# A change to a kernel

A Trainium2 kernel in Tile for eight cores. Each change is traced through the code before it is run; then its result is given, and at the end why.

## The inputs

From the reference program:

~~~python
kernel_name = 'mk_seq_preln_d1_jaxref_r8_a8774b'
~~~

The reference program's inputs, by name, type and shape, before any split over the cores:

~~~text
L0_attn_x: bfloat16 [16, 512, 128]
L0_attn_delta: bfloat16 [128, 16, 1]
L0_attn_alpha: bfloat16 [128, 16, 1]
L0_attn_beta: bfloat16 [128, 16, 1]
L0_attn_gamma: bfloat16 [128, 16]
L0_attn_omega: bfloat16 [128]
L0_ffn_wqkv: bfloat16 [2, 128, 1536]
L0_ffn_q_scale: bfloat16 [2, 64]
L0_ffn_k_scale: bfloat16 [2, 64]
L0_ffn_wo: bfloat16 [2, 512, 128]
L0_ffn_ln_g: bfloat16 [2, 128]
L0_ffn_ln_b: bfloat16 [2, 128]
L0_ffn_w1: bfloat16 [2, 128, 682]
L0_ffn_b1: bfloat16 [2, 682]
L0_ffn_w2: bfloat16 [2, 341, 128]
L0_ffn_b2: bfloat16 [2, 128]
~~~

## The kernel

This version passes the check below. Parts that the changes do not touch are left out, as marked.

~~~python
import numpy as np
import ml_dtypes
import concourse.bass as bass
from concourse import mybir
F = mybir.dt.float32
B = mybir.dt.bfloat16
ACT = mybir.ActivationFunctionType
ALU = mybir.AluOpType
AX = mybir.AxisListType
NEG = -1.0e30
def input_shard_spec():
    return {"L0_attn_x": (("core_a", "core_b", "hbm"), None, None)}
def _consts():
    p = np.arange(128)
    c = {}
    eye = np.eye(128, dtype=np.float32)
    c["ident"] = eye
    c["mdl"] = (p[:, None] % 16 == np.arange(16)[None, :]).astype(np.float32)
    c["cmat"] = eye - 1.0 / 128
    c["oned"] = np.full((128, 128), 1.0 / 128, np.float32)
    R = np.zeros((128, 128), np.float32)
    for h in range(2):
        for d in range(32):
            R[h * 64 + d, h * 64 + d + 32] = -1.0
            R[h * 64 + d + 32, h * 64 + d] = 1.0
    c["rott"] = R.T.copy()
    ssel = np.zeros((128, 4, 32), np.float32)
    for k in range(4):
        ssel[:64, k, 2 * k] = 1
        ssel[64:, k, 2 * k + 1] = 1
    c["ssel"] = ssel.reshape(128, -1)
    q = np.arange(64)
    key = np.arange(128)
    m = np.where((key[None, :] - 64 > q[:, None]) | (key[None, :] < q[:, None]), NEG, 0.0)
    m0 = np.where(key[None, :] < 64, NEG, m)
    c["masks"] = np.concatenate([m, m], 0)
    c["masks0"] = np.concatenate([m0, m], 0)
    mtv = np.zeros((128, 10, 128), np.float32)
    for v in range(10):
        w, pr = (v // 2, v % 2) if v < 8 else (0, v - 8)
        mtv[:64, v] = m if v < 8 else m0
        mtv[64 + 8 * w + 4 * pr:64 + 8 * w + 4 * pr + 4, v] = 1
    c["mtv"] = mtv.reshape(128, -1)
    rr0 = np.zeros((128, 8, 64), np.float32)
    rr0[:64] = np.eye(64)[:, None, :]
    rr0 = rr0.reshape(128, 4, 128)
    for r in range(32):
        rr0[64 + r, r % 4] = 1
    c["rr0"] = rr0.reshape(128, -1)
    half = np.arange(0, 64, 2, dtype=np.float64)
    inv = 1.0 / 10000.0 ** (half / 64)
    t = np.arange(1024, dtype=np.float64)[:512]
    fr = inv[:, None] * t[None, :]
    base = (half + 0.4 * 64) / (1.4 * 64)
    sc = base[:, None] ** ((t[None, :] - 256) / 32.0)
    rep = lambda a: np.concatenate([a] * 4, 0)
    tabs = [np.cos(fr) * sc * 8, np.sin(fr) * sc * 8, np.cos(fr) / sc, np.sin(fr) / sc]
    c["tabs"] = np.stack([rep(a) for a in tabs], 1).reshape(128, -1)
    small = {}
    small["ident32"] = eye
    small["msel"] = (p[:, None] // 16 == np.arange(8)[None, :]).astype(np.float32)
    ar = np.arange(8)
    small["mjt"] = (ar[None, :, None] - (p // 16)[:, None, None] == ar[None, None, :]).astype(np.float32).reshape(128, 64)
    small["tau"] = np.tile(ar, (128, 1)).astype(np.float32)
    small["jp1"] = np.tile(np.arange(1, 9), (128, 1)).astype(np.float32)
    small["j7"] = (7 - p // 16)[:, None].astype(np.float32)
    small["l20"] = np.full((128, 1), 20 * np.log(2.0), np.float32)
    small["eps"] = np.full((128, 1), 1e-5, np.float32)
    return c, small
def _pack(d, dtype):
    off, parts, o = {}, [], 0
    for k, v in d.items():
        off[k] = (o, v.shape[1])
        parts.append(v)
        o += v.shape[1]
    return off, np.concatenate(parts, 1).astype(dtype)
def kernel(tc, ins, outs):
    nc = tc.nc
    V, A, G, T = nc.vector, nc.scalar, nc.gpsimd, nc.tensor
    with (
        tc.sbuf_pool(name="const", bufs=1) as cp,
        tc.psum_pool(name="ps", bufs=1) as pp,
        nc.allow_low_precision(reason="bf16 activations"),
    ):
        _body(tc, nc, V, A, G, T, cp, pp, ins, outs)
def _body(tc, nc, V, A, G, T, cp, pp, ins, outs):
    emx = tc.sbuf_pool(name="ema", bufs=1)
    wk = emx.__enter__()
    cb, cs = _consts()
    boff = {}
    bparts = []
    for ci, keys in enumerate((("ident", "mdl"), ("rott", "ssel", "tabs"), ("rr0", "masks", "masks0", "mtv", "cmat", "oned"))):
        off, dat = _pack({k: cb[k] for k in keys}, ml_dtypes.bfloat16)
        boff.update({k: (ci,) + v for k, v in off.items()})
        bparts.append(dat)
# ... lines 96 to 106 stand in the diff
    par = cp.tile([128, 65], B, name="par")
    for i, nm in enumerate(["delta", "alpha", "beta"]):
        nc.scalar.dma_start(out=par[:, 16 * i:16 * i + 16], in_=ins["L0_attn_" + nm][:, :, :].rearrange("d n o -> d (n o)"))
    nc.scalar.dma_start(out=par[:, 48:64], in_=ins["L0_attn_gamma"][:, :])
    nc.scalar.dma_start(out=par[:, 64:65], in_=ins["L0_attn_omega"][:].unsqueeze(1))
    A.preload_act_table_set("natural_log_exp_and_others")
    sm = cp.tile([128, sdat.shape[1]], F, name="sm")
    nc.sync.dma_start(out=sm[:], in_=sdram[:, :])
    cbt = []
    for i, dat in enumerate(bparts):
        cbt.append(cp.tile([128, dat.shape[1]], B, name=f"cbt{i}"))
    def load_cb(i):
        nc.sync.dma_start(out=cbt[i][:], in_=nc.inline_tensor(bparts[i], name=f"cbf{i}")[:, :])
    load_cb(0)
    wqkv = [cp.tile([128, 1536], B, name=f"wqkv{l}") for l in range(2)]
    wo = [cp.tile([128, 4, 128], B, name=f"wo{l}") for l in range(2)]
    w1 = [cp.tile([128, 682], B, name=f"w1{l}") for l in range(2)]
    w2 = [cp.tile([128, 3, 128], B, name=f"w2{l}") for l in range(2)]
    def load_w(l):
        nc.sync.dma_start(out=wo[l][:], in_=ins["L0_ffn_wo"][l, :, :].rearrange("(k p) d -> p k d", p=128))
        nc.sync.dma_start(out=w1[l][:], in_=ins["L0_ffn_w1"][l, :, :])
        nc.sync.dma_start(out=w2[l][:, 0:2, :], in_=ins["L0_ffn_w2"][l, 0:256, :].rearrange("(k p) d -> p k d", p=128))
        nc.sync.dma_start(out=w2[l][0:85, 2, :], in_=ins["L0_ffn_w2"][l, 256:341, :])
    load_cb(1)
    nc.sync.dma_start(out=wqkv[0][:], in_=ins["L0_ffn_wqkv"][0, :, :])
    rows = cp.tile([22, 128], B, name="rows")
    G.memset(rows[:], 0.0)
    nc.sync.dma_start(out=rows[0:2, :].rearrange("l (h d) -> l h d", h=2), in_=ins["L0_ffn_q_scale"][:, :].unsqueeze(1).broadcast_to([2, 2, 64]))
    nc.sync.dma_start(out=rows[2:4, :].rearrange("l (h d) -> l h d", h=2), in_=ins["L0_ffn_k_scale"][:, :].unsqueeze(1).broadcast_to([2, 2, 64]))
    nc.sync.dma_start(out=rows[4:6, :], in_=ins["L0_ffn_ln_g"][:, :])
    nc.sync.dma_start(out=rows[6:8, :], in_=ins["L0_ffn_ln_b"][:, :])
    nc.sync.dma_start(out=rows[8:10, :], in_=ins["L0_ffn_b2"][:, :])
    b1v = ins["L0_ffn_b1"][:, :].rearrange("l (a c) -> (l a) c", a=2)
    for q in range(4):
        nc.sync.dma_start(out=rows[10 + 3 * q:12 + 3 * q, :], in_=b1v[q, 0:256].rearrange("(k p) -> k p", k=2))
    for q in range(4):
        nc.sync.dma_start(out=rows[12 + 3 * q:13 + 3 * q, 0:85], in_=b1v[q:q + 1, 256:341])
    load_cb(2)
    load_w(0)
    nc.sync.dma_start(out=wqkv[1][:], in_=ins["L0_ffn_wqkv"][1, :, :])
    load_w(1)
    def CB(k):
        i, o, n = boff[k]
        return cbt[i][:, o:o + n]
    def CS(k):
        o, n = soff[k]
        return sm[:, o:o + n]
    ident = CB("ident")
    mdl = CB("mdl")
    def ln_tok(src, dst, tag, act_js):
        st = wk.tile([128, 8, 6], F, name="st" + tag)
        mv = wk.tile([128, 8, 2], F, name="mv" + tag)
        rs = wk.tile([128, 8], F, name="rs" + tag)
        for j in range(8):
            V.bn_stats(st[:, j, :], src[:, j, :])
        for j in range(8):
            V.bn_aggr(mv[:, j, :], st[:, j, :])
        A.activation(rs[:], mv[:, :, 1], ACT.Ln, bias=CS("eps"))
        A.activation(rs[:], rs[:], ACT.Exp, scale=-0.5)
        nb = wk.tile([128, 8], F, name="nb" + tag)
        V.scalar_tensor_tensor(nb[:], mv[:, :, 0], -1.0, rs[:], op0=ALU.mult, op1=ALU.mult)
        for j in range(8):
            v = src[:, j, :].rearrange("p (g d) -> p g d", g=8)
            if j in act_js:
                A.activation(dst(j), v, ACT.Identity, scale=rs[:, j:j + 1], bias=nb[:, j:j + 1])
            else:
                V.tensor_scalar(dst(j), v, mv[:, j, 0:1], rs[:, j:j + 1], op0=ALU.subtract, op1=ALU.mult)
    xnj = wk.tile([128, 8, 8, 16], B, name="xnj")
    ln_tok(xt, lambda j: xnj[:, :, j, :], "a", (1, 4, 7))
    ups = one(B, 1024)
    for g in range(8):
        T.transpose(ups[:, 128 * g:128 * g + 128], xnj[:, g, :, :].rearrange("p j d -> p (j d)"), ident)
    sg = wk.tile([128, 32], F, name="sg")
    V.tensor_scalar_max(sg[:], par[:, 0:32], -87.0)
    A.activation(sg[:], sg[:], ACT.Exp, scale=-1.0)
    V.tensor_scalar(sg[:], sg[:], 1.0, None, op0=ALU.add)
    V.reciprocal(sg[:], sg[:])
    rh = wk.tile([128, 2, 16], F, name="rh")
    qt = wk.tile([128, 16], F, name="qt")
    V.tensor_tensor(qt[:], sg[:, 0:16], sg[:, 16:32], op=ALU.mult)
    V.tensor_scalar(qt[:], qt[:], -1.0, 1.0, op0=ALU.mult, op1=ALU.add)
    A.activation(rh[:, 0, :], qt[:], ACT.Ln)
    V.tensor_tensor(rh[:, 1, :], par[:, 32:48], par[:, 48:64], op=ALU.mult)
    V.scalar_tensor_tensor(rh[:, 1, :], rh[:, 1, :], 0.25, sg[:, 0:16], op0=ALU.mult, op1=ALU.mult)
    sel = wk.tile([128, 8, 8, 16], B, name="sel")
    G.tensor_copy(sel[:], ident.rearrange("p (g d) -> p g d", g=8).unsqueeze(2).broadcast_to([128, 8, 8, 16]))
    mexp = wk.tile([128, 16, 128], B, name="mexp")
    G.tensor_copy(mexp[:], mdl.unsqueeze(2).broadcast_to([128, 16, 128]))
    def spread(dst, src, n, nm):
# ... lines 196 to 199 left out
        for g in range(8):
            w = sel[:, g, :, :].rearrange("p j d -> p (j d)")
            T.matmul(dst[:, g, :], w, hi[:], start=True, stop=False)
            T.matmul(dst[:, g, :], w, lo[:], start=False, stop=True)
    gpt = one()
    gp3 = gpt[:, 0:256].rearrange("p (g n) -> p g n", g=8)
    spread(gp3, rh[:].rearrange("p a n -> p (a n)"), 32, "a")
    e1 = wk.tile([128, 8, 8, 2], B, name="e1")
    A.activation(e1[:].rearrange("p e g h -> p g h e"), gp3[:, :, 0:16].rearrange("p g (h e) -> p g h e", h=2), ACT.Exp, scale=CS("j7"))
    U = wk.tile([128, 8, 128], B, name="U")
    A.activation(U[:].rearrange("p g c -> p (g c)"), ups[:], ACT.Copy)
    selt = wk.tile([128, 2, 16, 8], F, name="selt")
    lcs = wk.tile([128, 2, 16], F, name="lcs")
    for i in range(2):
        V.tensor_tensor(selt[:, i, :, :].rearrange("p (g h) e -> p g h e", h=2),
                        gp3[:, :, 16 * i:16 * i + 16].rearrange("p g (h e) -> p g h e", h=2),
                        CS("msel").unsqueeze(1).unsqueeze(1).broadcast_to([128, 8, 2, 8]), op=ALU.mult)
    V.reduce_sum(lcs[:].rearrange("p a b -> p (a b)"), selt[:].rearrange("p a b c -> p (a b) c"), axis=AX.X)
    q8 = wk.tile([128, 16], F, name="q8")
    A.activation(q8[:], lcs[:, 0, :], ACT.Exp, scale=8.0)
    D0 = wk.tile([128, 16, 2, 64], F, name="D0")
    for i in range(2):
        A.activation(D0[:, 8 * i:8 * i + 8, :, :].rearrange("p g b c -> p g (b c)"), q8[:, 8 * i:8 * i + 8].unsqueeze(2).broadcast_to([128, 8, 128]), ACT.Copy)
        G.memset(D0[:, 8 * i:8 * i + 8, :, 0:1], 0.0)
    W1 = wk.tile([128, 8, 16, 16], B, name="W1")
    V.tensor_tensor(W1[:], e1[:].rearrange("p e g h -> p e (g h)").unsqueeze(2).broadcast_to([128, 8, 16, 16]),
                    mexp[:, :, 0:16].unsqueeze(1).broadcast_to([128, 8, 16, 16]), op=ALU.mult)
    H = wk.tile([128, 2056], B, name="H")
    G.memset(H[:, 0:1], 0.0)
    sps = []
    for half in range(2):
        sp = [sb(), sb()]
        for i in range(8):
            gn = half * 8 + i
            T.matmul(sp[i // 4][:, (i % 4) * 128:(i % 4) * 128 + 128], W1[:, :, :, gn].rearrange("p e d -> p (e d)"), U[:, gn // 2, :], start=True, stop=True)
        sps.append(sp)
    kx = wk.tile([128, 8, 16], F, name="kx")
    G.tensor_tensor(kx[:], rh[:, 0, :].unsqueeze(1).broadcast_to([128, 8, 16]), CS("tau").unsqueeze(2).broadcast_to([128, 8, 16]), op=ALU.mult)
    A.activation(kx[:], kx[:], ACT.Exp)
    G.tensor_tensor(kx[:], kx[:], rh[:, 1, :].unsqueeze(1).broadcast_to([128, 8, 16]), op=ALU.mult)
    kl = wk.tile([128, 8], F, name="kl")
    V.reduce_sum(kl[:], kx[:], axis=AX.X)
    V.tensor_tensor(kl[:, 0:1], kl[:, 0:1], par[:, 64:65], op=ALU.add)
    e2 = wk.tile([128, 16, 8], F, name="e2")
    V.tensor_tensor(e2[:], lcs[:, 0, :].unsqueeze(2).broadcast_to([128, 16, 8]), CS("jp1").unsqueeze(1).broadcast_to([128, 16, 8]), op=ALU.mult)
    A.activation(e2[:], e2[:], ACT.Exp)
    e2b = wk.tile([128, 16, 8], B, name="e2b")
    V.tensor_tensor(e2b[:], e2[:], lcs[:, 1, :].unsqueeze(2).broadcast_to([128, 16, 8]), op=ALU.mult)
    k3p = one()
    k3v = k3p[:, 0:64].rearrange("p (g t) -> p g t", g=8)
    spread(k3v, kl[:], 8, "b")
    def scan(half):
        for q in range(2):
            o = half * 1024 + q * 512
            V.tensor_tensor_scan(H[:, 1 + o:1 + o + 512], D0[:].rearrange("p g b c -> p (g b c)")[:, o:o + 512],
                                 sps[half][q][:], 0.0, op0=ALU.mult, op1=ALU.add)
    scan(0)
    W2 = wk.tile([128, 16, 128], B, name="W2")
    k3m = wk.tile([128, 8, 8, 8], F, name="k3m")
    k3 = wk.tile([128, 64], B, name="k3")
    W3 = wk.tile([128, 16, 64], B, name="W3")
    V.tensor_tensor(k3m[:], k3v.unsqueeze(2).broadcast_to([128, 8, 8, 8]), CS("mjt").rearrange("p (j t) -> p j t", j=8).unsqueeze(1).broadcast_to([128, 8, 8, 8]), op=ALU.mult)
    V.reduce_sum(k3[:], k3m[:].rearrange("p g j t -> p (g j) t"), axis=AX.X)
    V.tensor_tensor(W3[:], k3[:].unsqueeze(1).broadcast_to([128, 16, 64]), mexp[:, :, 0:64], op=ALU.mult)
    V.tensor_tensor(W2[:], e2b[:].rearrange("p a j -> p (a j)").unsqueeze(1).broadcast_to([128, 16, 128]), mexp[:], op=ALU.mult)
    scan(1)
    G.memset(H[:, 0:1024].rearrange("p (a c) -> p a c", c=64)[:, :, 0:1], 0.0)
    G.memset(H[:, 1024:2048].rearrange("p (a c) -> p a c", c=64)[:, :, 0:1], 0.0)
    yp = [sb(), sb()]
    x1 = cp.tile([128, 8, 128], F, name="x1")
    for hf in range(2):
        for g in range(4 * hf, 4 * hf + 4):
            o = yp[g // 4][:, (g % 4) * 128:(g % 4) * 128 + 128]
            T.matmul(o, U[:, g, :], W3[:, :, 8 * g:8 * g + 8].rearrange("p d j -> p j d"), start=True, stop=False)
            for nh in range(2):
                gn = 2 * g + nh
                T.matmul(o, H[:, gn * 128:gn * 128 + 128], W2[:, :, 8 * gn:8 * gn + 8].rearrange("p d j -> p j d"), start=False, stop=nh == 1)
        V.tensor_tensor(x1[:].rearrange("p j (g d) -> p g j d", g=8)[:, 4 * hf:4 * hf + 4],
                        yp[hf][:].rearrange("p (g j d) -> p g j d", g=4, j=8),
                        xt[:].rearrange("p j (g d) -> p g j d", g=8)[:, 4 * hf:4 * hf + 4], op=ALU.add)
    tp_ = one(B, 1024)
    T.transpose(tp_[:, 0:22], rows[:], ident[0:22, 0:22])
    cf = cp.tile([128, 22], F, name="cf")
    V.tensor_copy(cf[:], tp_[:, 0:22])
    lbb = cp.tile([128, 2], B, name="lbb")
    V.tensor_copy(lbb[:], tp_[:, 6:8])
    tabs, w1f, w1c, b1f = [], [], [], []
# ... lines 287 to 298 stand in the diff
            T.matmul(wc[:, 0:341], CB("cmat"), w1f[l][:, 341 * hf:341 * hf + 341], start=True, stop=True)
            V.tensor_copy(w1c[l][:, 341 * hf:341 * hf + 341], wc[:, 0:341])
        bp = one()
        for ag in range(2):
            for k in range(3):
                n = 128 if k < 2 else 85
                o = 341 * ag + 128 * k
# ... lines 306 to 312 stand in the diff
    for j in range(8):
        T.transpose(xps[:, 128 * j:128 * j + 128], x2[:, j, :], ident)
    X = cp.tile([128, 1024], F, name="X")
    for b in range(2):
        A.activation(X[:, 512 * b:512 * b + 512].rearrange("p (c j) -> p j c", j=8), xps[:].rearrange("p (j c) -> p j c", j=8)[:, :, 64 * b:64 * b + 64], ACT.Copy)
    emx.__exit__(None, None, None)
# ... lines 319 to 328 stand in the diff
        G.memset(va[:, :, :, 64:65], 1.0)
        G.memset(vb[0:64, 0, :, :], 0.0)
        G.memset(kf[:, :, 0:64], 0.0)
        VA.append(va); VB.append(vb); KF.append(kf)
    osb = cp.tile([128, 1024], B, name="osb")
    HA, HF = [], []
    for b in range(2):
        for lst, nm in ((HA, "ha"), (HF, "hf")):
            t = wk.tile([128, 512], B, name=f"{nm}{b}")
            G.memset(t[64:128, 0:1], 0.0)
            lst.append(t)
    def shift_in(b, h):
# ... lines 341 to 504 stand in the diff
            T.matmul(gp_[0:n, :], w1c[l][:, 341 + 128 * k:341 + 128 * k + n], hn[:], start=True, stop=True)
# ... lines 506 to 527 stand in the diff
                o = op[j // 4][64 * b:64 * b + 64, (j % 4) * 128:(j % 4) * 128 + 128]
                T.matmul(o, xc_[:, j::8], ident, start=True, stop=False)
                for k in range(3):
                    n = 128 if k < 2 else 85
                    T.matmul(o, gt[0:n, k, j::8], w2[l][0:n, k, :], start=False, stop=k == 2)
# ... lines 533 to 569 stand in the diff
~~~

## The check

Each version is built for the chip and then run in the instruction-level simulator with its race detector on. The run must end, and the outputs must be finite and agree with the reference within bounds. A version can fail by a data race, a semaphore race, a deadlock, NaN or inf, wrong values, a read of memory that it has not written, or a refusal by the build. The simulator fills memory that was never written with NaN and refuses most reads of bytes that still belong to an earlier tile. Tile gives a tile its slot at its first write; tiles of one tag take their slots in the order in which the code first writes them, while other ready work may be reordered; a deadlock over slots is found when the kernel is built. The race detector takes semaphore waits and drains, with what follows from them, as order. Queue order serves between TensorE's matmuls and transposes, except in the row-tile case below; on another engine it does not order a compute instruction's write after an earlier compute instruction's read, whatever the distance. It also counts as data races, when nothing orders them, two engines on one PSUM bank and 32-partition quadrant, reads included; two matmuls from different row tiles of one tiling mode into one bank and quadrant; and two Pool instructions in which different Q7 cores both read or both write the same 16 partitions, the cores being counted from each operand's start partition. A wait on an engine's compute instruction covers its earlier compute instructions. Most reads of SBUF or PSUM bytes last written under another tensor's name are refused, padding included.

## Change 1, to the kernel above

~~~diff
--- before.py
+++ after.py
@@ -96,11 +96,12 @@
     soff, sdat = _pack(cs, np.float32)
     sdram = nc.inline_tensor(sdat, name="cf32")
     def one(dt=F, n=512):
-        return pp.tile([128, n], dt, tag="one", bufs=3, name="one")
+        return pp.tile([128, n], dt, tag="one", bufs=4, name="one")
     def sb():
         return pp.tile([128, 512], F, tag="sb", bufs=4, name="sb")
     E = mybir.EngineType
-    msx = tc.manual_schedule(engines={E.Activation})
+    MS = {E.Activation}
+    msx = tc.manual_schedule(engines=MS)
     msx.__enter__()
     xt = wk.tile([128, 8, 128], B, name="xt")
     nc.sync.dma_start(out=xt[:], in_=ins["L0_attn_x"][:, :, :].rearrange("b (c j) d -> (b c) j d", j=8))
@@ -287,12 +288,12 @@
     for l in range(2):
         tabs.append(cp.tile([128, 4, 512], B, name=f"tb{l}"))
         w1c.append(cp.tile([128, 682], B, name=f"w1c{l}"))
-        w1f.append(cp.tile([128, 682], B, name=f"w1f{l}"))
+        w1f.append(None)
         b1f.append(cp.tile([128, 6], F, name=f"b1f{l}"))
-    def mktab(l):
-        for i in range(4):
+    def mktab(l, i):
             V.tensor_scalar(tabs[l][:, i, :], CB("tabs")[:, 512 * i:512 * i + 512], cf[:, l + 2 * (i // 2):l + 2 * (i // 2) + 1], None, op0=ALU.mult)
     def mkw1(l):
+        w1f[l] = cp.tile([128, 682], B, name="w1f")
         V.tensor_scalar(w1f[l][:], w1[l][:], cf[:, 4 + l:5 + l], None, op0=ALU.mult)
         for hf in range(2):
             wc = one()
@@ -306,7 +307,8 @@
                 T.matmul(bp[0:n, 3 * ag + k:3 * ag + k + 1], w1[l][:, o:o + n], lbb[:, l:l + 1], start=True, stop=True)
         for (lo, hi, c0, c1) in [(0, 128, 0, 2), (0, 128, 3, 5), (0, 85, 2, 3), (0, 85, 5, 6)]:
             V.tensor_tensor(b1f[l][lo:hi, c0:c1], bp[lo:hi, c0:c1], cf[lo:hi, 10 + 6 * l + c0:10 + 6 * l + c1], op=ALU.add)
-    mktab(0)
+    for i in range(4):
+        mktab(0, i)
     x2 = wk.tile([128, 8, 128], B, name="x2")
     ln_tok(x1, lambda j: x2[:, j, :].rearrange("p (g d) -> p g d", g=8), "b", (1, 4, 7))
     xps = one(B, 1024)
@@ -319,10 +321,11 @@
     wkx = tc.sbuf_pool(name="work", bufs=1, reuse_waits="tile")
     wk = wkx.__enter__()
     Rr, VA, VB, KF = [], [], [], []
-    for b in range(2):
-        t = cp.tile([96, 512], B, name=f"Rr{b}")
+    for i in range(4):
+        t = cp.tile([80, 512], B, name=f"Rr{i}")
         G.tensor_copy(t[0:64, :], CB("rr0")[0:64, :])
         Rr.append(t)
+    for b in range(2):
         va = cp.tile([128, 4, 8, 65], B, name=f"VA{b}")
         vb = cp.tile([128, 4, 8, 65], B, name=f"VB{b}")
         kf = cp.tile([128, 4, 576], B, name=f"KF{b}")
@@ -341,164 +344,164 @@
         xb = X[:, 512 * b:512 * b + 512]
         G.tensor_copy(h[0:64, :], xb[0:64, :])
         A.activation(h[64:128, 1:512], xb[64:128, 0:511], ACT.Copy)
-    def attn(l, b):
-        h = HA[b]
-        shift_in(b, h)
-        va, vb, kf, rr = VA[b], VB[b], KF[b], Rr[b]
-        tb = tabs[l]
-        rab = wk.tile([128, 8, 2, 512], B, name=f"rab{b}")
-        sqs = {}
-        rnb = wk.tile([128, 8, 512], B, name=f"rnb{b}")
-        yield 0.6
-        def rnorm(hf):
-            ssp = one()
-            for k in range(4):
-                for g in range(4):
-                    T.matmul(ssp[32 * g:32 * g + 32, 0:128], CB("ssel")[:, 32 * k:32 * k + 32], sqs[4 * hf + k][:, 128 * g:128 * g + 128],
-                             start=k == 0, stop=k == 3, tile_position=(0, 32 * g))
-            ssm = wk.tile([128, 128], F, name=f"ssm{b}", bufs=2)
-            V.tensor_scalar_max(ssm[:], ssp[:, 0:128], 1e-24)
-            A.activation(ssm[:], ssm[:], ACT.Ln, scale=2.0**40)
-            rn = wk.tile([128, 128], B, name=f"rn{b}", bufs=2)
-            A.activation(rn[:], ssm[:], ACT.Exp, scale=-0.5, bias=CS("l20"))
-            rd = tc.dram_tile([32, 4, 128], B, name=f"rd{l}{b}{hf}")
-            nc.sync.dma_start(out=rd[:].rearrange("r g t -> g r t"), in_=rn[:])
-            for pr in range(2):
-                nc.sync.dma_start(out=rnb[64 * pr:64 * pr + 64, 4 * hf:4 * hf + 4, :],
-                                  in_=rd[pr:8:2, :, :].rearrange("r g t -> r (g t)").unsqueeze(0).broadcast_to([64, 4, 512]))
-        def vproj(i):
+    def vstage(l, b):
+        h, va, vb = HA[b], VA[b], VB[b]
+        for i in range(4):
+            yield [("P", .3), ("A", .5)], False
             vp = one()
             T.matmul(vp[:], h[:, 128 * i:128 * i + 128], wqkv[l][:, 1024:1536], start=True, stop=True)
             A.activation(va[:, i, :, 0:64], vp[:].rearrange("p (h d) -> p h d", h=8), ACT.Copy)
-        for k in range(8):
+        nc.sync.dma_start(out=vb[64:128, :, :, :], in_=va[0:64, :, :, :])
+        nc.sync.dma_start(out=vb[0:64, 1:4, :, :], in_=va[64:128, 0:3, :, :])
+    def heads(l, b, g, rab2, qf, oT, vst):
+        h, va, vb, kf, rr, tb = HA[b], VA[b], VB[b], KF[b], Rr[2 * b + g], tabs[l]
+        u = f"{b}{g}"
+        blocks = [2 * g, 2 * g + 1, 4 + 2 * g, 5 + 2 * g]
+        rab = rab2[:, g]
+        rnb = wk.tile([128, 4, 512], B, name=f"rnb{u}")
+        sqs = []
+        for n, k in enumerate(blocks):
+            yield [("P", .3), ("A", .5), ("D", .65 + (.35 if n == 3 else 0)), ("G", 0 if n == 3 else 1.1)], False
             qp = one()
             qc = wk.tile([128, 512], B, name=f"qc{b}", bufs=3)
             T.matmul(qp[:], wqkv[l][:, 128 * k:128 * k + 128], h[:], start=True, stop=True)
             A.activation(qc[:], qp[:], ACT.Copy)
-            sq = sqs[k] = wk.tile([128, 512], B, name=f"sq{b}", bufs=6)
-            if k in (3, 7):
-                V.tensor_tensor(sq[:], qc[:], qc[:], op=ALU.mult)
-            else:
-                G.tensor_tensor(sq[:], qc[:], qc[:], op=ALU.mult)
+            sq = wk.tile([128, 512], B, name=f"sq{b}", bufs=4)
+            (V if n == 3 else G).tensor_tensor(sq[:], qc[:], qc[:], op=ALU.mult)
+            sqs.append(sq)
             i = 2 * (k // 4)
-            V.tensor_tensor(rab[:, k, :, :], qc[:].unsqueeze(1).broadcast_to([128, 2, 512]), tb[:, i:i + 2, :], op=ALU.mult)
-            if k == 4:
-                rnorm(0)
-            yield 1.0
-        vproj(0)
-        rnorm(1)
-        yield 1.0
-        for i in range(1, 4):
-            vproj(i)
-            yield 0.6
-        nc.sync.dma_start(out=vb[64:128, :, :, :], in_=va[0:64, :, :, :])
-        nc.sync.dma_start(out=vb[0:64, 1:4, :, :], in_=va[64:128, 0:3, :, :])
-        qf = wk.tile([128, 4, 512], B, name=f"qf{b}")
-        for k in range(8):
+            V.tensor_tensor(rab[:, n, :, :], qc[:].unsqueeze(1).broadcast_to([128, 2, 512]), tb[:, i:i + 2, :], op=ALU.mult)
+        yield [("P", 1.0), ("D", .2), ("A", .2), ("A", .3), ("L", 5.0)], True
+        ssp = one()
+        for n in range(4):
+            for t in range(4):
+                T.matmul(ssp[32 * t:32 * t + 32, 0:128], CB("ssel")[:, 32 * n:32 * n + 32], sqs[n][:, 128 * t:128 * t + 128],
+                         start=n == 0, stop=n == 3, tile_position=(0, 32 * t))
+        ssm = wk.tile([128, 128], F, name=f"ssm{b}", bufs=2)
+        V.tensor_scalar_max(ssm[:], ssp[:, 0:128], 1e-24)
+        A.activation(ssm[:], ssm[:], ACT.Ln, scale=2.0**40)
+        rn = wk.tile([128, 128], B, name=f"rn{b}", bufs=2)
+        A.activation(rn[:], ssm[:], ACT.Exp, scale=-0.5, bias=CS("l20"))
+        rd = tc.dram_tile([32, 4, 128], B, name=f"rd{l}{u}")
+        nc.sync.dma_start(out=rd[:].rearrange("r g t -> g r t"), in_=rn[:])
+        for pr in range(2):
+            nc.sync.dma_start(out=rnb[64 * pr:64 * pr + 64, :, :],
+                              in_=rd[pr:8:2, :, :].rearrange("r g t -> r (g t)").unsqueeze(0).broadcast_to([64, 4, 512]))
+        for n, k in enumerate(blocks):
+            yield [("P", .5), ("D", .6)], n == 0
             rp = one()
-            T.matmul(rp[:], ident, rab[:, k, 0, :], start=True, stop=False)
-            T.matmul(rp[:], CB("rott"), rab[:, k, 1, :], start=False, stop=True)
+            T.matmul(rp[:], ident, rab[:, n, 0, :], start=True, stop=False)
+            T.matmul(rp[:], CB("rott"), rab[:, n, 1, :], start=False, stop=True)
             dst = qf[:, k, :] if k < 4 else kf[:, k - 4, 64:576]
-            V.tensor_tensor(dst, rp[:], rnb[:, k, :], op=ALU.mult)
-            yield 0.7
-        mx = wk.tile([128, 4, 8], F, name=f"mx{b}")
-        for w in range(4):
+            V.tensor_tensor(dst, rp[:], rnb[:, n, :], op=ALU.mult)
+        mx = wk.tile([128, 2, 2, 4], F, name=f"mx{u}")
+        for wp in range(2):
+            yield [("P", 1.2), ("D", .65), ("D", .65)], wp == 0
             s = [sb(), sb()]
             for pr in range(2):
-                T.matmul(s[pr][:], ident, CB("masks0" if w == 0 else "masks").unsqueeze(1).broadcast_to([128, 4, 128]), start=True, stop=True)
-            for k in range(4):
-                for w2 in range(2):
-                    for pr in range(2):
-                        t0 = 64 * (2 * w + w2)
-                        T.matmul(s[pr][64 * w2:64 * w2 + 64, 128 * k:128 * k + 128], qf[64 * pr:64 * pr + 64, k, t0:t0 + 64],
-                                 kf[64 * pr:64 * pr + 64, k, t0:t0 + 128], start=False, stop=True, skip_group_check=True)
+                if wp == 0:
+                    T.matmul(s[pr][:, 0:256], ident, CB("masks0").unsqueeze(1).broadcast_to([128, 2, 128]), start=True, stop=True)
+                    T.matmul(s[pr][:, 256:512], ident, CB("masks").unsqueeze(1).broadcast_to([128, 2, 128]), start=False, stop=True, skip_group_check=True)
+                else:
+                    T.matmul(s[pr][:], ident, CB("masks").unsqueeze(1).broadcast_to([128, 4, 128]), start=True, stop=True)
+            for w in range(2):
+                for k in range(2):
+                    for w2 in range(2):
+                        for pr in range(2):
+                            t0 = 64 * (4 * wp + 2 * w + w2)
+                            T.matmul(s[pr][64 * w2:64 * w2 + 64, 128 * (2 * w + k):128 * (2 * w + k) + 128], qf[64 * pr:64 * pr + 64, 2 * g + k, t0:t0 + 64],
+                                     kf[64 * pr:64 * pr + 64, 2 * g + k, t0:t0 + 128], start=False, stop=True, skip_group_check=True)
             for pr in range(2):
-                V.reduce_max(mx[:, w, 4 * pr:4 * pr + 4], s[pr][:].rearrange("p (b c) -> p b c", c=128), axis=AX.X)
-            yield 1.2
-        mxb = wk.tile([128, 32], B, name=f"mxb{b}")
-        V.tensor_scalar_mul(mxb[:], mx[:].rearrange("p a b -> p (a b)"), -1.0)
+                V.reduce_max(mx[:, wp, pr, :], s[pr][:].rearrange("p (b c) -> p b c", c=128), axis=AX.X)
+        yield [("D", .1), ("P", .2), ("D", .6)], True
+        mxb = wk.tile([128, 16], B, name=f"mxb{u}")
+        V.tensor_scalar_mul(mxb[:], mx[:].rearrange("p a b c -> p (a b c)"), -1.0)
         mp = one()
-        T.matmul(mp[64:96, 0:128], mxb[:], ident, start=True, stop=True, tile_position=(0, 64))
-        V.tensor_tensor(rr[64:96, :].rearrange("p (k f) -> p k f", k=4), mp[64:96, 0:128].unsqueeze(1).broadcast_to([32, 4, 128]),
-                        CB("rr0")[64:96, :].rearrange("p (k f) -> p k f", k=4), op=ALU.mult)
-        yield 1.5
-        oT = wk.tile([128, 4, 512], B, name=f"oT{b}")
-        pts, obs = [None] * 4, [None] * 4
-        def sT(w):
+        T.matmul(mp[64:80, 0:128], mxb[:], ident, start=True, stop=True, tile_position=(0, 64))
+        V.tensor_tensor(rr[64:80, :].rearrange("p (k f) -> p k f", k=4), mp[64:80, 0:128].unsqueeze(1).broadcast_to([16, 4, 128]),
+                        CB("rr0")[64:80, :].rearrange("p (k f) -> p k f", k=4), op=ALU.mult)
+        pts = []
+        for wp in range(2):
+            yield [("P", 1.2), ("A", .5), ("A", .5)], wp == 0
             s = [sb(), sb()]
             for pr in range(2):
-                mt = lambda v: CB("mtv")[0:96, 128 * v:128 * v + 128]
-                if w == 0:
+                mt = lambda v: CB("mtv")[0:80, 128 * v:128 * v + 128]
+                v = 2 * wp + pr
+                if wp == 0:
+                    s4 = s[pr][:, 0:256].rearrange("p (k w q) -> p k w q", k=2, w=2)
+                    r4 = rr[:, 0:256].rearrange("p (k w q) -> p k w q", k=2, w=2)
+                    T.matmul(s4[:, :, 0, :], mt(8 + pr), r4[:, :, 0, :], start=True, stop=True)
+                    T.matmul(s4[:, :, 1, :], mt(v), r4[:, :, 1, :], start=False, stop=True, skip_group_check=True)
+                    T.matmul(s[pr][:, 256:512], mt(v), rr[:, 256:512], start=False, stop=True, skip_group_check=True)
+                else:
+                    T.matmul(s[pr][:], mt(v), rr[:], start=True, stop=True)
+            for w in range(2):
+                for k in range(2):
                     for w2 in range(2):
-                        T.matmul(s[pr][:].rearrange("p (k w q) -> p k w q", k=4, w=2)[:, :, w2, :], mt(8 + pr if w2 == 0 else pr),
-                                 rr[:].rearrange("p (k w q) -> p k w q", k=4, w=2)[:, :, w2, :], start=w2 == 0, stop=True, skip_group_check=True)
-                else:
-                    T.matmul(s[pr][:], mt(2 * w + pr), rr[:], start=True, stop=True)
-            for k in range(4):
-                for w2 in range(2):
-                    for pr in range(2):
-                        t0 = 64 * (2 * w + w2)
-                        o = (2 * k + w2) * 64
-                        T.matmul(s[pr][:, o:o + 64], kf[64 * pr:64 * pr + 64, k, t0:t0 + 128],
-                                 qf[64 * pr:64 * pr + 64, k, t0:t0 + 64], start=False, stop=True, skip_group_check=True)
-            pt = wk.tile([128, 2, 4, 2, 64], B, name=f"pt{b}", bufs=2)
+                        for pr in range(2):
+                            t0 = 64 * (4 * wp + 2 * w + w2)
+                            o = (4 * w + 2 * k + w2) * 64
+                            T.matmul(s[pr][:, o:o + 64], kf[64 * pr:64 * pr + 64, 2 * g + k, t0:t0 + 128],
+                                     qf[64 * pr:64 * pr + 64, 2 * g + k, t0:t0 + 64], start=False, stop=True, skip_group_check=True)
+            pt = wk.tile([128, 2, 2, 2, 2, 64], B, name=f"pt{u}", bufs=2)
             for pr in range(2):
-                A.activation(pt[:, pr, :, :, :].rearrange("p k w q -> p (k w q)"), s[pr][:], ACT.Exp)
-            pts[w] = pt
-        def av_(w):
-            pt = pts[w]
+                A.activation(pt[:, pr].rearrange("p v k w q -> p (v k w q)"), s[pr][:], ACT.Exp)
+            pts.append(pt)
+        for _ in vst:
+            pass
+        obs = []
+        for wp in range(2):
+            yield [("P", .5), ("D", .5), ("D", .5)], wp == 0
+            pt = pts[wp]
+            ob = wk.tile([128, 2, 2, 2, 64], B, name=f"ob{u}", bufs=2)
             av = [sb(), sb()]
-            ob = wk.tile([128, 4, 2, 64], B, name=f"ob{b}", bufs=2)
             for pr in range(2):
-                for k in range(4):
-                    for w2 in range(2):
-                        vv = va if w2 == 1 else vb
-                        T.matmul(av[pr][64 * w2:64 * w2 + 64, 65 * k:65 * k + 65], pt[:, pr, k, w2, :], vv[:, w, 2 * k + pr, :], start=True, stop=True)
-                av4 = av[pr][:, 0:260].rearrange("p (k d) -> p k d", d=65)
-                rc = wk.tile([128, 4, 1], F, name=f"rc{b}", bufs=2)
+                for w in range(2):
+                    for k in range(2):
+                        for w2 in range(2):
+                            vv = va if w2 == 1 else vb
+                            n = 2 * w + k
+                            T.matmul(av[pr][64 * w2:64 * w2 + 64, 65 * n:65 * n + 65], pt[:, pr, w, k, w2, :], vv[:, 2 * wp + w, 2 * (2 * g + k) + pr, :], start=True, stop=True)
+                av4 = av[pr][:, 0:260].rearrange("p (n d) -> p n d", d=65)
+                rc = wk.tile([128, 4, 1], F, name=f"rc{u}", bufs=2)
                 V.reciprocal(rc[:], av4[:, :, 64:65])
-                V.tensor_tensor(ob[:, :, pr, :], av4[:, :, 0:64], rc[:].broadcast_to([128, 4, 64]), op=ALU.mult)
-            obs[w] = ob
-        def ot_(w):
+                V.tensor_tensor(ob[:, :, :, pr, :].rearrange("p w k d -> p (w k) d"), av4[:, :, 0:64], rc[:].broadcast_to([128, 4, 64]), op=ALU.mult)
+            obs.append(ob)
+        for wp in range(2):
+            yield [("P", .4), ("A", .5)], wp == 0
             tp = one(B, 1024)
-            for k in range(4):
-                T.transpose(tp[:, 128 * k:128 * k + 128], obs[w][:, k, :, :].rearrange("p a d -> p (a d)"), ident)
-            A.activation(oT[:, :, 128 * w:128 * w + 128], tp[:, 0:512].rearrange("p (k t) -> p k t", k=4), ACT.Copy)
-        for w in range(6):
-            if w < 4:
-                sT(w)
-            if 1 <= w < 5:
-                av_(w - 1)
-            if w >= 2:
-                ot_(w - 2)
-            yield 1.6
+            for w in range(2):
+                for k in range(2):
+                    n = 2 * w + k
+                    T.transpose(tp[:, 128 * n:128 * n + 128], obs[wp][:, w, k, :, :].rearrange("p a d -> p (a d)"), ident)
+            A.activation(oT[:, 2 * g:2 * g + 2, 256 * wp:256 * wp + 256].rearrange("p k (w t) -> p w k t", w=2),
+                         tp[:, 0:512].rearrange("p (w k t) -> p w k t", w=2, k=2), ACT.Copy)
+    def ffn(l, b, oT):
+        xb = X[:, 512 * b:512 * b + 512]
+        h = HF[b]
+        yield [("P", 1.0), ("D", .6), ("A", .5)], True
         wop = one()
         for k in range(4):
             T.matmul(wop[:], wo[l][:, k, :], oT[:, k, :], start=k == 0, stop=k == 3)
-        xb = X[:, 512 * b:512 * b + 512]
         V.tensor_tensor(xb, wop[:], xb, op=ALU.add)
-        yield 1.5
-    def ffn(l, b):
-        h = HF[b]
         shift_in(b, h)
-        yield 1.0
+        yield [("P", .3), ("A", .5)], True
         xc = one()
         T.matmul(xc[:], CB("cmat"), h[:], start=True, stop=True)
         sq = wk.tile([128, 512], B, name=f"fsq{b}")
         A.activation(sq[:], xc[:], ACT.Square)
-        yield 1.0
+        yield [("P", .3), ("A", .55), ("A", .5)], True
         vp = one()
         T.matmul(vp[:], CB("oned"), sq[:], start=True, stop=True)
-        lv = wk.tile([128, 512], F, name=f"flv{b}")
+        lv = wk.tile([128, 512], F, name="flv")
         A.activation(lv[:], vp[:], ACT.Ln, bias=CS("eps"))
         rs = wk.tile([128, 512], B, name=f"frs{b}")
         A.activation(rs[:], lv[:], ACT.Exp, scale=-0.5)
-        yield 1.5
+        yield [("D", .35), ("P", .3), ("A", 4.4)], True
         hn = wk.tile([128, 512], B, name=f"fhn{b}")
         V.tensor_tensor(hn[:], h[:], rs[:], op=ALU.mult)
         gt = wk.tile([128, 3, 512], B, name=f"gt{b}")
         ge = wk.tile([128, 3, 512], B, name=f"ge{b}")
-        yield 0.5
         for k in range(3):
             n = 128 if k < 2 else 85
             gp_ = one()
@@ -506,22 +509,22 @@
             A.activation(ge[0:n, k, :], gp_[0:n, :], ACT.Gelu, bias=b1f[l][0:n, 3 + k:4 + k])
         if not (l == 1 and b == 1):
             A.preload_act_table_set("natural_log_exp_and_others")
-        yield 2.5
         for k in range(3):
+            yield [("P", .3), ("D", .7)], k == 0
             n = 128 if k < 2 else 85
             ap_ = one()
             T.matmul(ap_[0:n, :], w1c[l][:, 128 * k:128 * k + n], hn[:], start=True, stop=True)
             V.scalar_tensor_tensor(gt[0:n, k, :], ap_[0:n, :], b1f[l][0:n, k:k + 1], ge[0:n, k, :], op0=ALU.add, op1=ALU.mult)
-            yield 0.7
-        xb = X[:, 512 * b:512 * b + 512]
         if l == 0:
+            yield [("P", .8), ("D", .6), ("A", .5)], True
             op = one()
             for k in range(3):
                 n = 128 if k < 2 else 85
                 T.matmul(op[:], w2[l][0:n, k, :], gt[0:n, k, :], start=k == 0, stop=k == 2)
             V.scalar_tensor_tensor(xb, op[:], cf[:, 8 + l:9 + l], xb, op0=ALU.add, op1=ALU.add)
         else:
-            xc_ = wk.tile([128, 512], B, name=f"xcb{b}")
+            yield [("P", 2.5), ("D", .6), ("D", .6)], True
+            xc_ = wk.tile([128, 512], B, name=f"fsq{b}")
             G.tensor_scalar(xc_[:], xb, cf[:, 9:10], None, op0=ALU.add)
             op = [sb(), sb()]
             for j in range(8):
@@ -533,37 +536,77 @@
             for hf in range(2):
                 V.tensor_tensor(osb[64 * b:64 * b + 64, 512 * hf:512 * hf + 512], op[hf][64 * b:64 * b + 64, :],
                                 x1[64 * b:64 * b + 64, 4 * hf:4 * hf + 4, :].rearrange("p j d -> p (j d)"), op=ALU.add)
-        yield 1.0
-    def stream(b):
+    def params(l):
+        yield [("D", 1.5), ("P", 1.0)], False
+        mkw1(l)
+        if l == 0:
+            for i in range(4):
+                yield [("D", .3)], False
+                mktab(1, i)
+    def batch(b):
         for l in range(2):
-            yield from attn(l, b)
+            shift_in(b, HA[b])
+            rab2 = wk.tile([128, 2, 4, 2, 512], B, name=f"rab{b}")
+            qf = wk.tile([128, 4, 512], B, name=f"qf{b}")
+            oT = wk.tile([128, 4, 512], B, name=f"oT{b}")
+            vst = vstage(l, b)
+            yield [heads(l, b, 0, rab2, qf, oT, vst), heads(l, b, 1, rab2, qf, oT, vst), vst] + ([params(l)] if b == 0 else [])
+            yield [ffn(l, b, oT)]
+    free = {k: 0.0 for k in "PADGL"}
+    class Run:
+        def __init__(self, gen, t, bias):
+            self.gen, self.base, self.done, self.bias = gen, t, t, bias
+            self.step = next(gen, None)
+        def start(self):
+            ops, bar = self.step
+            return max(self.done if bar else self.base, free[ops[0][0]])
+        def emit(self):
+            ops, bar = self.step
+            if bar:
+                self.base = self.done
+            t = self.base
+            for e, d in ops:
+                if e == "L":
+                    t += d
+                    continue
+                t = max(t, free[e]) + d
+                free[e] = t
+                t += 0.15
+            self.done = max(self.done, t)
+            self.step = next(self.gen, None)
+    every = None
+    ctl = [batch(0), batch(1)]
+    live = [[Run(s, 0.0, 0.4 * n + 3.0 * b) for n, s in enumerate(next(ctl[b]))] for b in range(2)]
+    ended = []
+    while len(ended) < 2:
+        cand = [(r.start() + r.bias, b, n) for b in range(2) for n, r in enumerate(live[b]) if r.step is not None]
+        _, b, n = min(cand)
+        live[b][n].emit()
+        if all(r.step is None for r in live[b]):
+            t = max(r.done for r in live[b])
+            nxt = next(ctl[b], None)
+            if nxt is not None:
+                live[b] = [Run(s, t, 0.4 * n + 3.0 * b) for n, s in enumerate(nxt)]
+                continue
+            live[b] = []
+            ended.append(b)
             if b == 0:
-                mkw1(l)
-                if l == 0:
-                    mktab(1)
-            yield from ffn(l, b)
-    g = [stream(0), stream(1)]
-    vt = [0.0, 6.0]
-    for x in g[0]:
-        vt[0] += x
-        while vt[1] < vt[0]:
-            vt[1] += next(g[1])
-    every = wk.tile([128, 8, 2, 512], B, name="rab0")[:].rearrange("p r h f -> p r (h f)")
+                assert len(ended) == 1
+                msx.__exit__(None, None, None)
+                every = wk.tile([128, 2, 4, 2, 512], B, name="rab0")[:].rearrange("p a r h f -> p (a r) (h f)")
+                ccx = tc.collective(replica_groups=[list(range(8))], shared_outs=[every], sems=2)
+                cc = ccx.__enter__()
+                cc.remote_dma_broadcast_einops(every[0:64, :, :], osb[0:64, :], remote_sem=cc.sems[0], repeat="R p f -> S p R f")
+                msx = tc.manual_schedule(engines=MS)
+                msx.__enter__()
     msx.__exit__(None, None, None)
-    ccx = tc.collective(replica_groups=[list(range(8))], shared_outs=[every], sems=2)
-    cc = ccx.__enter__()
-    cc.remote_dma_broadcast_einops(every[0:64, :, :], osb[0:64, :], remote_sem=cc.sems[0], repeat="R p f -> S p R f")
-    msx = tc.manual_schedule(engines={E.Activation})
-    msx.__enter__()
-    for x in g[1]:
-        pass
-    msx.__exit__(None, None, None)
-    cc.remote_dma_broadcast_einops(every[64:128, :, :], osb[64:128, :], remote_sem=cc.sems[1], repeat="R p f -> S p R f")
     o = outs[0][:, :, :].rearrange("(r b) (c j) d -> b c r (j d)", b=2, j=8)
-    for b in range(2):
+    def out_dma(b):
         cc.wait_inc(cc.sems[b], 16, acquire=[every[64 * b:64 * b + 64, :, :]])
-    ccx.__exit__(None, None, None)
-    for b in range(2):
         for r in range(4):
             (nc.sync if r % 2 else nc.scalar).dma_start(out=o[b, :, 2 * r:2 * r + 2, :], in_=every[64 * b:64 * b + 64, 2 * r:2 * r + 2, :])
+    out_dma(0)
+    cc.remote_dma_broadcast_einops(every[64:128, :, :], osb[64:128, :], remote_sem=cc.sems[1], repeat="R p f -> S p R f")
+    out_dma(1)
+    ccx.__exit__(None, None, None)
     wkx.__exit__(None, None, None)
~~~

### Trace

1. Hunks in order.
- Tag `one` goes from 3 to 4 PSUM slots; `MS` names the manually scheduled engine set.
- `w1f` becomes one shared tag; `mktab` is split per table.
- `Rr` becomes four tiles of 80 rows.
- `attn` becomes `vstage` plus two `heads` generators per batch. Tags `sq{b}` (bufs 4), `qc{b}` (bufs 3), `ssm{b}` and `rn{b}` are shared by both `heads`; `rnb`, `mx`, `pt`, `ob` and `rc` are per group.
- `ffn` gets cost lists, a shared `flv`, and `xc_` under `fsq{b}`.
- `params`, `batch` and a greedy `Run` emitter replace the two fixed streams.
- The output tail sends batch 0 inside the loop, and `out_dma` waits per batch.

2. PSUM room. `one` has 4 slots and `sb` has 4. Each tile is 512 fp32 or 1024 bf16, which is 2 KiB. That makes 8 banks of 8, which fits exactly.

3. `w1f` at one slot: `mkw1(0)` writes it and its two `w1c` matmuls read it in the same call, before `mkw1(1)` writes again. No later line reads `w1f`, so the sharing is harmless.

4. `Rr` rows: `t[0:64]` is filled by the G copy, and `rr[64:80, :]` is written before the `mt(v)` matmuls read 0:80. The mask row index is 8w + 4pr + k, at most 15 with w, pr in 0..1 and k in 0..3. The operand `mx[:, wp, pr, (w k)]` gives column 8wp + 4pr + 2w + k. The matmul's column group is 2w + k, and for row r `rr0` selects column group r % 4. The indices agree.

5. Is the sharing of `sq{b}` sound? One `heads` writes four `sq` tiles, and their only readers are the `ssp` matmuls in its next step: `sqs[n][:, 128 * t:128 * t + 128]`. All four slots of `sq0` therefore stay taken until group 0's `ssp` runs. Group 1's first `sq` must wait for that. What matters is the code order between group 1's blocks and group 0's `ssp`, so the emitter has to be run by hand.

6. Emitter, batch 0. Biases are g0 0, g1 0.4, `vst` 0.8, `params` 1.2; batch 1 starts at 3.0. A block step has `bar` False, so `start()` is max(base, free[P]) with base 0.
- g0 n=0: P .3, A .95, D 1.75, G 3.0, done 3.15.
- g0 n=1: P .6, A 1.45, D 2.4, G 4.1.
- g0 n=2: P .9, A 1.95, D 3.05, G 5.2, done 5.35.
- g0 n=3: P 1.2, A 2.45, D 4.05, G stays 5.2, done 5.35.
The next g0 step is the `ssp` step with `bar` True, so its start is max(5.35, 1.2) = 5.35.

7. Continuing, g1 bids free[P] + 0.4 = 1.6, 1.9, 2.2, 2.5, all below 5.35. Its four blocks are emitted and P reaches 2.4. Then `vst` bids 3.2, 3.5, 3.8, 4.1, also below 5.35, and P reaches 3.6. Batch 1 bids 5.4 or more after g1 ends, and `params` bids free[D] + 1.2 = 8.2. The code order is thus g0 n0..n3, g1 n0..n3, `vp` 0..3, and only then g0's `ssp`.

8. Does g1 stop there? `qc0` has 3 slots. g1's n0, n1 and n2 take all three once g0's are read. Each `qc` is released only after its `sq` product and its `rab` product. The `sq` of g1 n0 needs a slot of `sq0`, and g0 holds all four. So the `qc` of g1 n3 cannot be written until g0's `ssp` matmuls have run.

9. Can `ssp` run early? It is a tile of tag `one`, and tiles of one tag are first written in code order. Before it come g1's `qp` n3, then `vp0`, `vp1`, `vp2`, `vp3`. The `qp` of n0..n2 are evacuated into `qc`. The `qp` of n3 is not, because its `A.activation(qc[:], qp[:], ACT.Copy)` has no `qc` slot. So `qp` n3, `vp0`, `vp1` and `vp2` fill the four slots, `vp3` waits, and `ssp` stands behind `vp3`.

10. Could Activation evacuate `vp0` ahead of the stuck `qc` copy? The code holds that engine under `tc.manual_schedule(engines=MS)` with `MS = {E.Activation}`. That context, by its name and use, keeps Activation in the written order, where the copy of g1 n3 precedes `A.activation(va[:, i, :, 0:64], ...)`. The Trainium skill also describes ScalarE's queue as strict FIFO, so a copy placed first blocks the following ones.

11. The ring: `qc` g1 n3 waits for `sq` g1 n0 on Pool; that waits for g0's `ssp`; that waits for a `one` slot after `vp3`; that waits for the `va` copies; those wait behind `qc` g1 n3. The removed code had bufs 6 for `sq` and ran `rnorm(0)` at k=4 in the same generator, ahead of `vproj`, so it had no such ring. Without the four `vp` steps in between, `ssp` would have found a slot; with them it does not.

12. Remaining places. `vst` is advanced both by its `Run` and by `for _ in vst`; the later exhausted `next(self.gen, None)` returns None, so nothing is emitted twice. `every` takes the tag `rab0` with the same shape as `rab2`, after batch 0 is finished. `flv` is written and read inside one step. None of these is met earlier.

13. Weighing. The order of step 7 is fixed by Python arithmetic with wide margins (4.1 against 5.35), so the ring does not depend on run-time timing. The one inference is that manual scheduling holds Activation to written order. The forecast is a slot deadlock, found when the kernel is built.

Verdict before the run: it deadlocks (chance of passing: 8 in 100).

### Result

The version deadlocked.

~~~text
concourse.bass_interp.DeadlockException: Deadlock detected!
Tile sb_688 (needed by I-690, InstMatmult from kernel.py::403) is waiting for a slot of tag 'sb' (without tag= or offset=, a tile's tag is its name) of pool 'ps' (bufs=4); all of that tag's slots are held by sb_620, sb_621, sb_644, sb_645.
Tile w1f_1177 (needed by I-1178, InstTensorScalarPtr from kernel.py::297) is waiting for a slot of tag 'w1f' (without tag= or offset=, a tile's tag is its name) of pool 'const' (bufs=1); all of that tag's slots are held by w1f_554.
Tile sq0_488 (needed by I-489, InstTensorTensor from kernel.py::370) is waiting for a slot of tag 'sq0' (without tag= or offset=, a tile's tag is its name) of pool 'work' (bufs=4); all of that tag's slots are held by sq0_460, sq0_467, sq0_474, sq0_481.
Tile qc0_506 (needed by I-508, InstActivation from kernel.py::368) is waiting for a slot of tag 'qc0' (without tag= or offset=, a tile's tag is its name) of pool 'work' (bufs=3); all of that tag's slots are held by qc0_485, qc0_492, qc0_499.
Tile one_521 (needed by I-522, InstMatmult from kernel.py::352) is waiting for a slot of tag 'one' (without tag= or offset=, a tile's tag is its name) of pool 'ps' (bufs=4); all of that tag's slots are held by one_505, one_512, one_515, one_518.
If the tiles on a line above must be live at the same time, raise bufs= for their tag or give some of them another tag.
Core 0, ins I-496, InstTensorTensor from kernel.py::370 deadlocked waiting for instruction I-489, InstTensorTensor from kernel.py::370 to start in instruction I-496
Core 0, ins I-503, InstTensorTensor from kernel.py::370 deadlocked waiting for instruction I-496, InstTensorTensor from kernel.py::370 to start in instruction I-503
Core 0, ins I-510, InstTensorTensor from kernel.py::370 deadlocked waiting for instruction I-508, InstActivation from kernel.py::368 to complete in instruction I-510
[cut]
~~~

## Trying a fix

Step 11 found this ring: `sq0_488` (I-489) is its `sq`, `qc0_506` (I-508) its n=3 copy, `one_521` (I-522) its `vp3`. The `sb_688` and `w1f_1177` lines likely follow from it; the message is cut. A fourth `qc` slot frees that copy without sixteen-slot squares.

~~~diff
--- before.py
+++ after.py
@@ -364,5 +364,5 @@
             yield [("P", .3), ("A", .5), ("D", .65 + (.35 if n == 3 else 0)), ("G", 0 if n == 3 else 1.1)], False
             qp = one()
-            qc = wk.tile([128, 512], B, name=f"qc{b}", bufs=3)
+            qc = wk.tile([128, 512], B, name=f"qc{b}", bufs=4)
             T.matmul(qp[:], wqkv[l][:, 128 * k:128 * k + 128], h[:], start=True, stop=True)
             A.activation(qc[:], qp[:], ACT.Copy)
~~~

Group 1's four copies can now reuse group 0's released `qc` slots, so Activation reaches the `va` copies, `one` drains, and `ssp` frees `sq`. Every other shared tag is read out before the code rewrites it. The two extra slots cost 2 KiB per partition; printed tiles then total about 206 KiB of roughly 208, whereas separate `sq` tags would need 8 KiB. Padding, and a race hidden in the new tail, remain the risks. Chance of passing: 74 in 100.

The patched version passed the check.

The pass confirms that a fourth `qc` slot opens the ring; the patched version was not run on a chip. It cures the fault: Activation can reach the `va` copies, and group 1's squares simply wait for group 0's `ssp`. Nothing of the change is undone and no order is added. It gives up 1 KiB per partition and batch. A fifth `sq{b}` slot would by count serve too, untested.

## Why change 1 failed

The deciding rule, given with the check, is that tiles of one tag are first written in code order. Activation's written order is the other half, read from `manual_schedule`. Before the change, `bufs=6` for `sq` and `rnorm(0)` at `k == 4`, ahead of `vproj(0)`, protected these lines: the readers of the first squares were written before the slots ran out.

On a chip. The build stops while the instructions are being ordered, so no program exists and nothing reaches a chip.

The trace in hindsight. The forecast was right. Steps 5 to 11 decided it, and recounting gives the same figures: done 5.35, `P` at 2.4 and 3.6, `vst` bids up to 4.1.

Step 10 rested on an inference, that manual scheduling keeps Activation in written order; the three `vp` slots still held fit it, and so does the pass of the patched version, though neither shows that wait directly. Step 3's harmless `w1f` is borne out: the patched version keeps its one slot and passes. Step 11's remark about leaving out the `vp` steps was not run.

To carry over. When two generators share a rotating tag and a scheduler chooses the code order, run its bids by hand and check whether the readers freeing one generator's tiles are written before the other generator's requests. Where they are not, include the other tags and the ordered engines that those readers must queue behind, here PSUM tag `one` and Activation's copies, and count whether every tile in front can still be emptied.
